# A change to a kernel

A Trainium2 kernel in Tile. Each change is traced through the code before it is run; then its result is given, and at the end why.

## The inputs

From the reference program:

~~~python
kernel_name = 'mk_gnn_preln_d4_gnn_r32_0f6624'
~~~

The reference program's inputs, by name, type and shape:

~~~text
x: float32 [3125, 128]
src: int32 [100000]
dst: int32 [100000]
edge_attr_64: float32 [100000, 64]
L0_gnn_Wself1: float32 [128, 128]
L0_gnn_Wneigh1: float32 [128, 128]
L0_gnn_b1: float32 [128]
L0_gnn_Wself2: float32 [128, 128]
L0_gnn_Wneigh2: float32 [128, 128]
L0_gnn_b2: float32 [128]
L0_gnn_Wself3: float32 [128, 128]
L0_gnn_Wneigh3: float32 [128, 128]
L0_gnn_b3: float32 [128]
L0_gnn_Wskip1: float32 [128, 128]
L0_gnn_Wskip2: float32 [128, 128]
L0_gnn_g1: float32 [128]
L0_gnn_beta1: float32 [128]
L0_gnn_g2: float32 [128]
L0_gnn_beta2: float32 [128]
L0_gnn_g3: float32 [128]
L0_gnn_beta3: float32 [128]
L0_gnn_a1: float32 []
L0_gnn_a2: float32 []
L0_gnn_a3: float32 []
L1_gnn_W: float32 [128, 128]
L1_gnn_b: float32 [128]
L2_gnn_W_gat: float32 [128, 128]
L2_gnn_att_src: float32 [128]
L2_gnn_att_dst: float32 [128]
L2_gnn_b_gat: float32 [128]
L2_gnn_W_l: float32 [128, 128]
L2_gnn_b_l: float32 [128]
L2_gnn_W_r: float32 [128, 128]
L3_gnn_W1: float32 [320, 256]
L3_gnn_b1: float32 [256]
L3_gnn_W2: float32 [256, 128]
L3_gnn_b2: float32 [128]
L3_gnn_U1: float32 [256, 256]
L3_gnn_b3: float32 [256]
L3_gnn_U2: float32 [256, 128]
L3_gnn_b4: float32 [128]
L3_gnn_gamma: float32 [128]
L3_gnn_beta: float32 [128]
~~~

## The kernel

This version passes the check below. Parts that the changes do not touch are left out, as marked.

~~~python
import math
from contextlib import ExitStack
import numpy as np
import concourse.bass as bass
from concourse import mybir
from concourse.bass import ds
from concourse.masks import make_identity
F32 = mybir.dt.float32
F32R = mybir.dt.float32r
BF16 = mybir.dt.bfloat16
F16 = mybir.dt.float16
I32 = mybir.dt.int32
U8 = mybir.dt.uint8
# ... lines 14 to 16 left out
ET = mybir.EngineType
PSUM = bass.MemoryType.PSUM
DRAM = bass.MemoryType.DRAM
N = 3125
D = 128
E = 100000
NP = 125
NT = 25
NE = 784
NR = 782
# ... lines 27 to 41 stand in the diff
RAW_AT = 3
E_BUFS = 4
AHEAD_E = 2
SHIFT = (35.0, 15.0)
SPREAD = 100.0
MAGIC = 12582912.0
EPS = 1e-5
AW = 3184
EW = max(m - d0 for d0, m, _ in PASSES) * NP
PW = max(d1 - m for _, m, d1 in PASSES) * NP
RW = max(d1 - d0 for d0, _, d1 in PASSES) * NP
BATCH = [(0, 2), (2, 4), (6, 4), (10, 4), (14, 4), (18, 4), (22, 3)]
NB = len(BATCH)
CH = [(t * NP, (t + n) * NP + (n % 2)) for t, n in BATCH]
PIECES = [(0, 3), (3, 5), (5, 7)]
LAST = 7
LAST6 = 7
# ... lines 59 to 88 left out
def tail_after():
    out = []
    for t0, n in TAIL[:-1]:
        r = math.sqrt((t0 + n) / NT)
        out.append(min(int((E * r + TAIL_SIGMA * math.sqrt(E * r * (1 - r))) / (128 * G3)), NG3 - 1))
    return out + [NG3 - 1]
TAIL_AFTER = tail_after()
NG = len(GROUPS)
def lo_engines():
    load, out = [0.0, 0.0, 0.0], []
    for _, g, w in GROUPS:
        load[2] += (62 + 9 * w) / 0.96 + 127
        for _ in range(g):
            load[2] += (66 + 9 * w / 4) / 0.96 + 120
            k = min(range(3), key=lambda j: load[j] + (489, 590, 170)[j])
            load[k] += (489, 590, 170)[k]
            out.append(k)
    return out
# ... lines 107 to 144 stand in the diff
        make_identity(nc, self.ident)
        self.eps = self.cp.tile([128, 1], F32, name="eps")
        nc.vector.memset(self.eps, EPS / 4)
        self.far = self.cp.tile([128, 1], F32, name="far")
        nc.vector.memset(self.far, 0.0)
        self.cnt3 = self.cp.tile([128, 1], F32, name="cnt3")
        self.flag = self.cp.tile([1, 1], I32, name="flag")
    def row(self, pool, name, n=D, parts=NP, src=None):
        t = pool.tile([parts, n], F32, name="r_" + name)
        self.nc.scalar.dma_start(t, row_bc(src if src is not None else self.T[name], parts))
# ... lines 155 to 159 left out
    def rsqrt(self, pool, v, n, eps):
        V = self.V
# ... lines 162 to 164 left out
        if eps is None:
# ... lines 166 to 175 left out
    def moments(self, pool, src, n):
        V = self.V
        st = pool.tile([NP, 4, 6], F32, name="st")
        mv = pool.tile([NP, 4, 2], F32, name="mv")
        for j in range(n):
            V.bn_stats(st[:, j, :], src[:, j, :])
# ... lines 182 to 184 left out
    def apply(self, pool, src, n, func, out, mv, rs):
        nm = pool.tile([NP, 4], F32, name="nm")
        self.V.scalar_tensor_tensor(nm[:, :n], mv[:, :n, 0], -1.0, rs[:, :n], op0=ALU.mult, op1=ALU.mult)
        for j in range(n):
            self.S.activation(out[:, j, :], src[:, j, :], func, scale=rs[:, j:j + 1], bias=nm[:, j:j + 1])
    def norm(self, pool, src, n, func, out, bits=False):
        mv = self.moments(pool, src, n)
        if bits:
# ... lines 193 to 206 stand in the diff
        w0i = self.cp.tile([1, NG], I32, name="w0i")
        nc.sync.dma_start(w0i, T["w0g"])
        with tc.tile_pool(name="ep", bufs=1, reuse_waits="tile") as ep, tc.tile_pool(name="ek", bufs=6, reuse_waits="tile") as ek, \
                tc.tile_pool(name="eps", bufs=4, reuse_waits="tile", space=PSUM) as eps:
            srci = ep.tile([128, NE], I32, name="srcb")
# ... lines 212 to 219 left out
            P.iota(io32, pattern=[[1, 512]], base=0, channel_multiplier=0)
# ... lines 221 to 232 left out
            for c0, c1 in ((0, 96), (96, NE)):
                sf, hi, q, nlo, k1, k2, wt, key = (f[n][:, c0:c1] for n in
# ... lines 235 to 253 left out
            q, nlo, wt, key = f["lo"], f["nlo"], f["wt"], f["key"]
# ... lines 255 to 257 left out
            for g, (i0, gn, w) in enumerate(GROUPS):
                if g % 8 == 0:
                    n = min(8, NG - g)
                    _, vals = nc.values_load_multi_w_load_instructions(
                        w0i[:, g:g + n], engines=[ET.DVE], min_val=0, max_val=N - 1,
                        skip_runtime_bounds_check_because="a destination is below N, and A is padded by the widest window")
                ps = eps.tile([126, 512], F32, name="ps")
# ... lines 265 to 281 left out
    def degrees(self):
        nc, V, S, cp = self.nc, self.V, self.S, self.cp
        self.deg = cp.tile([NT, NP], F32, name="deg")
        self.pmax = cp.tile([NT, 1], F32, name="pmax")
        self.dinv = cp.tile([NP, NT], F32, name="dinv")
        row = self.dp.tile([9, N], I32, name="degrow")
        nc.sync.dma_start(row, self.A[125:126, :, :N])
        self.inv_d = self.dp.tile([N], F32, name="inv_d")
        self.deg_d = self.dp.tile([N], F32, name="deg_d")
        with self.tc.tile_pool(name="dg", bufs=1, reuse_waits="tile") as dg, self.tc.tile_pool(name="dgp", bufs=1, reuse_waits="tile", space=PSUM) as dgp:
            t = dg.tile([NT, 9, NP], I32, name="t")
            nc.sync.dma_start(t, row.rearrange("h (t p) -> t h p", p=NP))
            V.tensor_reduce(self.pmax, t, axis=AX.XY, op=ALU.max)
            u = t.bitcast(U8).rearrange("t h (p b) -> t p h b", b=4)[:, :, :, :3]
            V.tensor_reduce(self.deg, u, axis=AX.XY, op=ALU.add)
            inv = dg.tile([NT, NP], F32, name="inv")
# ... lines 298 to 301 left out
            ps = dgp.tile([NP, 512], F32, name="ps")
            self.PE.transpose(ps[:, :NT], self.deg, self.ident[:NT, :NT])
            S.activation(self.dinv, ps[:, :NT], AF.Sqrt, bias=1.0)
            V.reciprocal(self.dinv, self.dinv)
    def tview(self, t, c0, c1):
# ... lines 307 to 441 stand in the diff
        self.nc.sync.dma_start(self.invr, row_bc(self.inv_d, 128))
    def dense_part(self):
        nc, tc, V, S, P, PE, T = self.nc, self.tc, self.V, self.S, self.P, self.PE, self.T
        nat = lambda d: d.rearrange("(t p) f -> p t f", p=NP)
        dram = lambda n: nat(self.dp.tile([N, D], F32, name=n + "_d"))
        with ExitStack() as st:
            self.A = st.enter_context(tc.tile_pool(name="Ap", bufs=1, reuse_waits="tile")).tile([126, 9, AW], I32, name="A")
            self.x1_d, self.x2_d, self.x3_d, self.h1_d, self.h3_d = map(dram, ("x1", "x2", "x3", "h1", "h3"))
            self.hg_d, self.hgat_d = dram("hg"), dram("hgat")
            self.sk_d = [dram("sk0"), dram("sk1")]
            self.pa_d = self.dp.tile([N, HID], F32, name="pa_d")
            self.pb_d = self.dp.tile([N + W3, HID], F32, name="pb_d")
            self.ad_d = self.dp.tile([N], F32, name="ad_d")
            self.asd = self.cp.tile([NP, NT, 2], F32, name="asd")
            x_in = nat(T["x"])
            self.build()
            self.degrees()
            s1 = ExitStack()
# ... lines 460 to 466 stand in the diff
            self.ndp = en("ndp", 1, space=PSUM)
            aps = en("aps", 1, space=PSUM)
            self.agg = [aps.tile([128, 512], F32, name=f"agg{c}") for c in range(NB)]
            def bc(r, n):
                return r.unsqueeze(1).to_broadcast([NP, n, D])
            def weights(names):
                out = []
                for k, name in enumerate(names):
                    v = T[name]
                    if len(v.shape) == 2:
                        out.append(wp.tile([D, D], F32, name=f"w{k}"))
                        nc.sync.dma_start(out[-1], v)
                    else:
                        out.append(wp.tile([NP, v.shape[0]], F32, name=f"w{k}"))
                        nc.sync.dma_start(out[-1], row_bc(v, NP))
                return out
            wsk = []
            for i in (1, 2):
                wsk.append(cw.tile([D, D], F32, name=f"wsk{i}"))
                nc.sync.dma_start(wsk[-1], T[f"L0_gnn_Wskip{i}"])
            def load(src, b, name, **kw):
                t0, n = BATCH[b]
                x = sp.tile([NP, 4, D], F32, name=name, **(kw or dict(bufs=2)))
                nc.sync.dma_start(x[:, :n, :], src[:, t0:t0 + n, :])
                return x
            def store(dst, b, x):
                t0, n = BATCH[b]
                nc.sync.dma_start(dst[:, t0:t0 + n, :], x[:, :n, :])
            def product(pairs, n):
                ps = self.bank()
                for j in range(n):
# ... lines 498 to 504 stand in the diff
                t0, n = BATCH[b]
                x = load(x_in, b, "xa")
                yield 2.5
                h = sp.tile([NP, 4, D], F32, name="h")
# ... lines 509 to 534 stand in the diff
            layer = {}
            def second(b, aggT, hT):
                t0, n = BATCH[b]
                k = load(self.sk_d[0], b, "xa")
# ... lines 539 to 554 stand in the diff
                x = load(x_in, b, "xa")
# ... lines 556 to 567 stand in the diff
                if 4 not in layer:
                    W1, Wg, bw = weights(["L1_gnn_W", "L2_gnn_W_gat", "L1_gnn_b"])
                    att = cw.tile([128, 2], F32, name="att")
                    nc.sync.dma_start(att[:, 0:1], T["L2_gnn_att_src"].unsqueeze(1))
                    nc.sync.dma_start(att[:, 1:2], T["L2_gnn_att_dst"].unsqueeze(1))
                    ps = self.bank()
                    PE.transpose(ps[:, 0, :], Wg, self.ident)
                    wgT = wp.tile([D, D], F32, name="w1")
                    V.tensor_copy(wgT, ps[:, 0, :])
                    ps = self.bank()
                    PE.matmul(ps[:, 0, :2], wgT, att, start=True, stop=True)
                    Wx = cw.tile([128, D + 2], F32, name="Wx")
                    P.tensor_copy(Wx[:, :D], Wg)
                    V.tensor_copy(Wx[:, D:], ps[:, 0, :2])
# ... lines 582 to 618 stand in the diff
            for n in ("x2", "x3"):
                if n in self.dbg:
                    nc.sync.dma_start(nat(self.dbg[n]), getattr(self, n + "_d"))
    def gat(self):
        nc, tc, V, S, P, PE, T = self.nc, self.tc, self.V, self.S, self.P, self.PE, self.T
        as_, ad = self.asd[:, :, 0], self.asd[:, :, 1]
        pin = tc.keep_in_program_order
        with ExitStack() as st:
            en = lambda name, bufs, **k: st.enter_context(tc.tile_pool(name=name, bufs=bufs, reuse_waits="tile", **k))
            g0, gy, g1, gb = en("g0", 1), en("gy", 2), en("g1", 1), en("gb", E_BUFS)
            gps, gacc = en("gps", 1, space=PSUM), en("gacc", 7, space=PSUM)
            hg = g1.tile([NP, NT, D], F32, name="hg")
            crow = g1.tile([NP, N], F32, name="crow")
            for i, (d0, _, d1) in enumerate(PASSES):
                q = nc.sync if i else P
                q.dma_start(crow[:, d0 * NP:d1 * NP], row_bc(self.ad_d[d0 * NP:d1 * NP], NP))
                if i == 0:
                    for t0, t1 in ((0, 6), (6, 14), (14, NT)):
                        (P if t0 == 0 else nc.sync).dma_start(hg[:, t0:t1, :], self.hg_d[:, t0:t1, :])
            hgs = g0.tile([NP, NT, D + 1], F32, name="hgs")
            sm = {n: g1.tile([NP, NT], F32, name="sm_" + n) for n in ("b", "amax", "m", "u", "w", "nw", "e2", "pself")}
            bg = self.row(g1, "L2_gnn_b_gat")
            bank = lambda: gps.tile([NP, 4, 128], F32, name="tp")
# ... lines 642 to 651 left out
            on = g1.tile([2, NP], F32, name="on")
# ... lines 653 to 691 left out
            def edges(d0, m, d1, acc, t, ep):
# ... lines 693 to 695 left out
                for d in range(d1 - d0):
                    last = d % 3 == 2 or d == d1 - d0 - 1
# ... lines 698 to 700 left out
            def finish(d0, d1, r, acc):
                final = d0 == PASSES[-1][0]
# ... lines 703 to 719 left out
                G = V if final else P
# ... lines 721 to 762 left out
            before = iter(())
            factors(PASSES[0][0], PASSES[0][2])
            for k, (d0, m, d1) in enumerate(PASSES):
                r = gb.tile([NP, RW], F32, name="r", bufs=2)[:, :(d1 - d0) * NP]
                acc = [gacc.tile([NP, 3, D + 1], F32, name="acc") for _ in range(d0, d1, 3)]
                ready = []
                for i in range(NT + AHEAD_E):
# ... lines 770 to 772 left out
                    if k == len(PASSES) - 1 and i == NT - 1:
                        for _ in before:
                            pass
                        before = finish(d0, d1, r, acc)
# ... lines 777 to 783 left out
                if k < len(PASSES) - 1:
                    for _ in before:
                        pass
                    before = finish(d0, d1, r, acc)
# ... lines 788 to 792 left out
    def windows(self, pool):
        nc, P, T = self.nc, self.P, self.T
        H = NE // 4
# ... lines 796 to 800 left out
        P.iota(ip, pattern=[[0, 1]], base=-64, channel_multiplier=1)
        P.iota(io, pattern=[[1, W3]], base=0, channel_multiplier=0)
        P.tensor_copy(ipf, ip)
        P.tensor_copy(iof, io)
        P.tensor_copy(w3f, w3b)
        P.tensor_scalar(col, w3f, ipf, None, op0=ALU.add)
        nc.sync.dma_start(self.win_d[:, NE:], e[:, NG3 + 1:])
        for i in range(0, NE, H):
            key = pool.tile([128, H], F32, name="key")
            dsti = key.bitcast(I32)
            nc.sync.dma_start(dsti, T["dstT"][:, i:i + H])
            P.tensor_copy(key, dsti)
            k = key.rearrange("p (g c) -> p g c", c=G3)
            w = w3f[:, i // G3:(i + H) // G3]
            P.tensor_tensor(k, k, w.unsqueeze(2).to_broadcast([128, H // G3, G3]), op=ALU.subtract)
            nc.sync.dma_start(self.win_d[:, i:i + H], key)
    def mean_part(self):
        nc, tc, V, S, P, PE, T = self.nc, self.tc, self.V, self.S, self.P, self.PE, self.T
        nat2 = lambda d: d.rearrange("(t p) f -> p t f", p=NP)
        self.srci = self.ctx.enter_context(tc.tile_pool(name="srcp", bufs=1, reuse_waits="tile", side="right")).tile([128, NE], I32, name="srci")
        s1 = ExitStack()
        en = lambda name, bufs, **k: s1.enter_context(tc.tile_pool(name=name, bufs=bufs, reuse_waits="tile", **k))
# ... lines 823 to 829 stand in the diff
        self.agg = [aps.tile([128, 512], F32, name=f"agg{c}") for c in range(NB)]
        Wl, Wr = self.mat(wp, "L2_gnn_W_l"), self.mat(wp, "L2_gnn_W_r")
        bl = self.row(wp, "L2_gnn_b_l")
        W1 = wp.tile([128, 2, HID], F32, name="W1")
        nc.sync.dma_start(W1, T["L3_gnn_W1"][:256].rearrange("(k p) n -> p k n", k=2))
        b1 = self.row(wp, "L3_gnn_b1", n=HID)
        nc.sync.dma_start(self.srci, T["srcT"])
        zz = sp.tile([NP, 4, D], F32, name="h").rearrange("p t f -> p (t f)")[:W3, :HID]
        P.memset(zz, 0.0)
        nc.sync.dma_start(self.pb_d[N:N + W3, :], zz)
        self.windows(en("win", 1))
        def prep(b, *_):
            t0, n = BATCH[b]
            h = sp.tile([NP, 4, D], F32, name="h")
            nc.sync.dma_start(h[:, :n, :], self.hgat_d[:, t0:t0 + n, :])
            yield 2.5
            return (yield from self.halves(h, n))
# ... lines 847 to 905 stand in the diff
            en = lambda name, bufs, **k: st.enter_context(tc.tile_pool(name=name, bufs=bufs, reuse_waits="tile", **k))
            wp = en("wp", 1)
            gp = en("gp", 4)
            zp = en("zp", 2, space=PSUM)
            qp = en("qp", 2, space=PSUM)
            self.tps = en("tps", 1, space=PSUM)
            self.tl = en("tl", 2)
            K = 64 + W3
            gsT = wp.tile([128, 2, A3W], F32, name="gsT")
            for c in range(0, A3W, 199):
                P.memset(gsT[:, :, c:c + 199], 0.0)
            w3i = wp.tile([1, NG3], I32, name="w3i")
            tc.keep_in_program_order(nc.sync.dma_start(w3i, T["w3g"]))
# ... lines 919 to 923 left out
            key = kf.rearrange("p (g c) -> p g c", c=G3)
# ... lines 925 to 929 left out
            got = {}
            def fetch(g):
                nt = min(G3, NR - g * G3)
# ... lines 933 to 946 left out
            for g in range(NG3):
                if g % 8 == 0:
                    n = min(8, NG3 - g)
                    why = "a destination is below N, and the rows and columns past N are padded"
                    _, vd = nc.values_load_multi_w_load_instructions(w3i[:, g:g + n], engines=[ET.DVE], min_val=0,
                                                                     max_val=N - 1, skip_runtime_bounds_check_because=why)
                    _, vs = nc.values_load_multi_w_load_instructions(w3i[:, g:g + n], engines=[ET.SP], min_val=0,
                                                                     max_val=N - 1, skip_runtime_bounds_check_because=why)
                nt = min(G3, NR - g * G3)
# ... lines 956 to 1012 left out
        V = self.V
# ... lines 1014 to 1022 left out
        for _ in range(3):
# ... lines 1024 to 1027 left out
    def tail(self, c, wt, gsT):
        nc, tc, V, S, P, PE, T = self.nc, self.tc, self.V, self.S, self.P, self.PE, self.T
        W2, U1, U2, b2, b3, b4, gam, bet = wt
        t0, n = TAIL[c]
        w, c0 = n * NP, t0 * NP
        tl, tps = self.tl, self.tps
        out = self.out.rearrange("(j q) f -> q j f", q=NP)
        bc = lambda r: r.unsqueeze(1).to_broadcast([NP, n, D])
        bank = lambda name: tps.tile([128, 512], F32, name=name)
# ... lines 1037 to 1043 left out
        ir = tl.tile([128, 512], F32, name="invr")
        nc.scalar.dma_start(ir[:, :w], row_bc(self.inv_d[c0:c0 + w], 128))
        hT = tl.tile([128, 4, NP], F32, name="hT")
        ps = quad(bank("ta"))
        self.transp(ps, h, n)
        self.evac_t(ps, n, hT)
        hTf = hT.rearrange("f t p -> f (t p)")
# ... lines 1051 to 1077 left out
        for _ in self.norm(tl, y, n, AF.Identity, y, bits=True):
# ... lines 1079 to 1084 left out
        V, PE = self.V, self.PE
        thr = gd.tile([1, NG3], F32, name="thr", bufs=1)
        at = [0] + [a + 1 for a in TAIL_AFTER[:-1]] + [NG3]
# ... lines 1088 to 1095 left out
        on = gd.tile([128, 1], F32, name="on", bufs=1)
        V.memset(on, 1.0)
        ps = self.tps.tile([128, 512], F32, name="ta")[:1, :]
# ... lines 1099 to 1105 left out
        V.tensor_tensor(w, w, thr, op=ALU.is_lt)
        V.tensor_reduce(f[:, 3:4], w, axis=AX.X, op=ALU.max)
        s = gd.tile([1, 1], F32, name="s", bufs=1)
        V.tensor_reduce(s, f, axis=AX.X, op=ALU.max)
        V.tensor_copy(self.flag, s)
    def general(self):
        nc, tc, V, S, P, PE, T = self.nc, self.tc, self.V, self.S, self.P, self.PE, self.T
        with ExitStack() as st:
            en = lambda name, bufs, **k: st.enter_context(tc.tile_pool(name=name, bufs=bufs, reuse_waits="tile", **k))
# ... lines 1115 to 1262 left out
                V.tensor_tensor(h, load(h1_d, i, D, "h1"), h, op=ALU.add)
# ... lines 1264 to 1293 left out
                at = sp.tile([NP, 2], F32, name="at")
# ... lines 1295 to 1368 left out
                V.tensor_copy(o, mm([(hT, big["W1"][:, 0, :])], HID))
                put(pa_d, i, o)
                o = sp.tile([NP, HID], F32, name="o7")
                V.tensor_tensor(o, mm([(hT, big["W1"][:, 1, :])], HID), R["L3_gnn_b1"], op=ALU.add)
# ... lines 1373 to 1406 left out
def emit(nc, tc, T, out, dbg=None):
    with ExitStack() as ctx:
        net = Net(ctx, nc, tc, T, out, dbg)
        net.dense_part()
        net.messages()
        v = nc.values_load(net.flag, min_val=0, max_val=1, skip_runtime_bounds_check_because="it is a comparison's 0 or 1")
        with tc.If(v > 0):
            net.general()
# ... lines 1415 to 1421 left out
    src = np.zeros(EP, np.int32)
    dst = np.full(EP, -100000, np.int32)
# ... lines 1424 to 1427 left out
    first = np.zeros(NE, np.int64)
# ... lines 1429 to 1443 left out
def kernel(**inputs):
# ... lines 1445 to 1449 left out
    T = {n: nc.dram_tensor(f"in_{n}_dram", a.shape, mybir.dt.from_np(a.dtype), kind="ExternalInput").ap()
# ... lines 1451 to 1456 left out
~~~

## The check

Each version is built for the chip and then run in the instruction-level simulator with its race detector on. The run must end, and the outputs must be finite and agree with the reference within bounds. A version can fail by a data race, a semaphore race, a deadlock, NaN or inf, wrong values, a read of memory that it has not written, or a refusal by the build. The simulator fills memory that was never written with NaN and refuses most reads of bytes that still belong to an earlier tile. Tile gives a tile its slot at its first write; tiles of one tag take their slots in the order in which the code first writes them, while other ready work may be reordered; a deadlock over slots is found when the kernel is built.

## Change 1, to the kernel above

~~~diff
--- before.py
+++ after.py
@@ -27,15 +27,17 @@
 EP = NE * 128
 HID = 256
 LOOK = 3
+AF_BUFS = 4
+LAT = 0.2
+AF_FIRST = 0.0
+LIVE = 2
+AGG_BUFS = 4
 SP_BUFS = 3
-ON_V = (0, 1, 2, 3, 4, 5, 6)
-EVAC_V = (0, 1, 3, 5)
-EVAC_V6 = (0,)
-EVAC_LAG = 1.0
 V_MORE = 0.0
+P_MORE = 0.0
 GA_BUFS = 8
 AHEAD3 = 3
-RING = 13
+RING = 12
 PASSES = [(0, 6, 12), (12, 18, 25)]
 SOURCES = list(range(NT))
 PE_LAG = 3
@@ -107,38 +109,88 @@
 LO_ENGINE = lo_engines()
 class Flow:
     def __init__(self):
-        self.now, self.live, self.n = 0.0, [], 0
-    def add(self, chain):
-        c = [self.now, self.n, chain]
+        self.busy = dict(V=0.0, S=0.0, P=0.0, PE=0.0)
+        self.t, self.last, self.live, self.waiting, self.n = 0.0, None, [], [], 0
+        self.free_at, self.taken = {}, set()
+    def issue(self, engine, cost):
+        if self.last not in (None, engine):
+            self.t += LAT
+        self.last = engine
+        self.t = self.busy[engine] = max(self.busy[engine], self.t) + cost
+    def ends(self, engine, cost):
+        return max(self.busy[engine], self.t) + cost
+    def at(self, t):
+        self.t, self.last = t, None
+    def add(self, chain, holds=False, after=0.0):
+        c = [self.t + after, self.n, chain, holds, False]
         self.n += 1
-        self.live.append(c)
+        if holds and sum(k[3] for k in self.live) >= LIVE:
+            self.waiting.append(c)
+        else:
+            self.live.append(c)
         return c
+    def ready(self, c):
+        return max(c[0], min(self.free_at.values())) if c[4] else c[0]
+    def first(self):
+        return min(((self.ready(c), c[1], c) for c in self.live), default=None, key=lambda x: x[:2])
     def step(self, c):
-        self.now = max(self.now, c[0])
-        dt = next(c[2], None)
-        if dt is None:
+        self.at(self.ready(c))
+        end = object()
+        more = next(c[2], end)
+        for k in self.taken:
+            self.free_at[k] = self.t + LAT
+        self.taken = set()
+        if more is end:
             self.live.remove(c)
+            if c[3] and self.waiting:
+                self.live.append(self.waiting.pop(0))
+                self.live[-1][0] = max(self.live[-1][0], self.t)
         else:
-            c[0] = self.now + dt
-    def go(self, dt):
-        self.now += dt
-        while True:
-            ready = [c for c in self.live if c[0] <= self.now]
-            if not ready:
-                return
-            self.step(min(ready, key=lambda c: c[:2]))
+            c[0] = self.t + LAT + (more if isinstance(more, float) else 0.0)
+            c[4] = more == "bank"
+    def done(self, c):
+        return c not in self.live and c not in self.waiting
     def until(self, c):
-        while c in self.live:
-            self.step(min(self.live, key=lambda c: c[:2]))
+        while not self.done(c):
+            self.step(self.first()[2])
     def drain(self):
         while self.live:
-            self.step(min(self.live, key=lambda c: c[:2]))
+            self.step(self.first()[2])
 def row_bc(ap, n):
     return ap.partition_broadcast(n)
+class Engine:
+    def __init__(self, net, key, engine):
+        self.net, self.key, self.engine = net, key, engine
+    def __getattr__(self, name):
+        f = getattr(self.engine, name)
+        if name == "dma_start":
+            return f
+        def emit(*a, **k):
+            i = f(*a, **k)
+            if self.net.flow is not None:
+                self.net.tc.keep_in_program_order(i)
+                self.net.flow.issue(self.key, self.cost(name, *a, **k))
+            return i
+        return emit
+    def cost(self, name, out, *a, **k):
+        n = math.prod(out.shape[1:])
+        if self.key == "PE":
+            return n / 2400 * (1 if name == "matmul" and a[0].dtype == F32R else 2 if name == "transpose" else 4)
+        if self.key == "S":
+            return 0.09 + 0.83e-3 * n + 0.093 * sum(not isinstance(k.get(x, 0.0), float) for x in ("scale", "bias"))
+        if self.key == "P":
+            return 0.15 + 2.1e-3 * n
+        if name in ("tensor_copy", "tensor_scalar"):
+            return 0.07 + 0.52e-3 * n * (2 if a and a[0].space == PSUM else 1) + (0.12 if n < 20 else 0.0)
+        if name == "bn_stats":
+            return 0.2
+        return (0.13 if name == "scalar_tensor_tensor" else 0.07) + 1.04e-3 * n + (0.12 if n < 20 else 0.0)
 class Net:
     def __init__(self, ctx, nc, tc, T, out, dbg):
         self.ctx, self.nc, self.tc, self.T, self.out, self.dbg = ctx, nc, tc, T, out, dbg or {}
-        self.V, self.S, self.P, self.PE = nc.vector, nc.scalar, nc.gpsimd, nc.tensor
+        self.flow = None
+        self.V, self.S, self.P, self.PE = (
+            Engine(self, k, e) for k, e in (("V", nc.vector), ("S", nc.scalar), ("P", nc.gpsimd), ("PE", nc.tensor)))
         self.cp = ctx.enter_context(tc.tile_pool(name="cp", bufs=1, reuse_waits="tile"))
         self.dp = ctx.enter_context(tc.tile_pool(name="dp", bufs=1, reuse_waits="tile", space=DRAM))
         self.ident = self.cp.tile([128, 128], F32, name="ident")
@@ -193,14 +245,14 @@
             rs = self.vrsqrt(pool, mv[:, :n, 1], n, EPS)
         else:
             rs = self.rsqrt(pool, mv[:, :, 1], n, EPS)
-        yield 0.3 * n + 1.2
+        yield
         self.apply(pool, src, n, func, out, mv, rs)
-        yield 0.4 * n + 0.2
+        yield
     def transp(self, ps, h, n):
         for j in range(n):
             self.PE.transpose(ps[:, j, :NP], h[:, j, :], self.ident[:NP, :NP])
     def evac_t(self, ps, n, out):
-        self.S.activation(out[:, :n, :], ps[:, :n, :NP], AF.Copy)
+        self.copy(out[:, :n, :], ps[:, :n, :NP])
     def build(self):
         nc, tc, V, S, P, T = self.nc, self.tc, self.V, self.S, self.P, self.T
         A = self.A
@@ -307,135 +359,150 @@
         k, h = divmod(t, 9)
         v = self.A[:NP, h, c0:c1].bitcast(U8).rearrange("p (c b) -> p c b", b=4)
         return v[:, :, k]
-    def aggregate(self, flow, need, used, done, order, seq):
-        V, S, PE = self.V, self.S, self.PE
-        load = [0.0, 0.0]
-        def add(t, nt, a, b):
-            c0, c1 = CH[a][0], CH[b - 1][1]
-            w = c1 - c0
-            parts = [need(t + i) for i in range(nt)]
-            af = self.afp.tile([NP, 1250], F32R, name="af")[:, :nt * w].rearrange("p (t w) -> p t w", t=nt)
-            k, h = divmod(t, 9)
-            v = self.A[:NP, h:h + nt, c0:c1].bitcast(U8).rearrange("p t (c b) -> p t c b", b=4)[:, :, :, k]
-            cost = (0.065 + 0.53e-3 * nt * w + V_MORE, 0.094 + 0.833e-3 * nt * w)
-            e = 0 if load[0] + cost[0] <= load[1] + cost[1] else 1
-            load[e] += cost[e]
-            if e:
-                S.activation(af, v, AF.Copy)
-            else:
-                V.tensor_copy(af, v)
-            for c in range(a, b):
-                for i in range(nt):
-                    for j, p in enumerate(parts[i]):
-                        PE.matmul(self.agg[c][:, :CH[c][1] - CH[c][0]], p,
-                                  af[:, i, CH[c][0] - c0:CH[c][1] - c0],
-                                  start=(t + i == seq[0] and j == 0), stop=(t + i == seq[-1] and j == 1))
-            flow.go(nt * w * 2 / 2400)
-        last = LAST if len(self.phases) > 1 else LAST6
-        pairs, i = [], NT - last
+    def copy(self, out, in_):
+        n, f = math.prod(out.shape[1:]), self.flow
+        v, s = 0.07 + 0.52e-3 * n * (2 if in_.space == PSUM else 1), 0.09 + 0.83e-3 * n
+        if f is not None and f.ends("V", v + V_MORE) <= f.ends("S", s):
+            self.V.tensor_copy(out, in_)
+        else:
+            self.S.activation(out, in_, AF.Copy)
+    def evac(self, b, scaled):
+        t0, n = BATCH[b]
+        w, c0, f = n * NP, t0 * NP, self.flow
+        o = self.aggp.tile([128, 500], F32, name="aggT", bufs=AGG_BUFS)[:, :w]
+        if not scaled:
+            self.copy(o, self.agg[b][:, :w])
+        elif f.ends("V", 0.07 + 1.04e-3 * w) <= max(f.ends("S", 0.09 + 0.83e-3 * w) + LAT, f.busy["P"]) + 0.15 + 2.1e-3 * w + P_MORE:
+            self.V.tensor_tensor(o, self.agg[b][:, :w], self.invr[:, c0:c0 + w], op=ALU.mult)
+        else:
+            self.S.activation(o, self.agg[b][:, :w], AF.Copy)
+            self.P.tensor_tensor(o, o, self.invr[:, c0:c0 + w], op=ALU.mult)
+        return o
+    def layers(self, phases, last, first=0):
+        flow = self.flow = Flow()
+        flow.free_at, self.free = {None: 0.0}, {None: None}
+        turn = [(b + first) % NB for b in range(NB)]
+        seq = [t for b in turn for t in range(BATCH[b][0], sum(BATCH[b]))]
+        batch = {t: b for b, (t0, n) in enumerate(BATCH) for t in range(t0, t0 + n)}
+        def run(phase, before):
+            r = dict(got=[None] * NB, sums=[None] * NB, at=[0.0] * NB, chain={}, evac={}, freed=[0.0] * NB)
+            def whole(b):
+                p = before and (before["sums"][b], before["got"][b][2])
+                r["got"][b] = yield from phase(b, *(p or (None, None)))
+                r["at"][b] = flow.t + LAT
+            def start(b):
+                if b not in r["chain"]:
+                    r["chain"][b] = flow.add(whole(b), True)
+            r["start"] = start
+            return r
+        count = LAST if len(phases) > 1 else LAST6
+        pairs, i = [], NT - count
         while i < NT:
             n = 2 if i + 1 < NT and seq[i + 1] == seq[i] + 1 and seq[i] % 9 < 8 else 1
             pairs.append((seq[i], n))
             i += n
-        for t in seq[:-last]:
-            for a, b in PIECES:
-                add(t, 1, a, b)
-            used(t)
-        for c in order:
-            for t, n in pairs:
-                add(t, n, c, c + 1)
-            done(c)
-        for t in seq[-last:]:
-            used(t)
-    def evac(self, b, scaled):
-        t0, n = BATCH[b]
-        w, c0 = n * NP, t0 * NP
-        o = self.aggp.tile([128, w], F32, name=f"aggT{b}")
-        if scaled and b in self.evac_v:
-            self.V.tensor_tensor(o, self.agg[b][:, :w], self.invr[:, c0:c0 + w], op=ALU.mult)
-        elif scaled:
-            self.S.activation(o, self.agg[b][:, :w], AF.Copy)
-            self.P.tensor_tensor(o, o, self.invr[:, c0:c0 + w], op=ALU.mult)
-        elif b % 2:
-            self.V.tensor_copy(o, self.agg[b][:, :w])
-        else:
-            self.S.activation(o, self.agg[b][:, :w], AF.Copy)
-        return o
-    def layers(self, phases, last, first=0):
-        flow = self.flow = Flow()
-        self.phases = phases
-        self.free = [None]
-        turn = [(b + first) % NB for b in range(NB)]
-        seq = [t for b in turn for t in range(BATCH[b][0], sum(BATCH[b]))]
-        runs = []
-        def run(phase, before):
-            r = dict(got=[None] * NB, sums=[None] * NB, chain={})
-            def whole(b):
-                p = before and (before["sums"][b], before["got"][b][2])
-                r["got"][b] = yield from phase(b, *(p or (None, None)))
-            def start(b):
-                if b not in r["chain"]:
-                    r["chain"][b] = flow.add(whole(b))
-            r["start"] = start
-            return r
-        cur = run(phases[0][0], None)
+        plan = [(t, 1, a, b) for t in seq[:-count] for a, b in PIECES]
+        plan += [(t, n, c, c + 1) for c in range(NB) for t, n in pairs]
+        todo, af, end = plan * len(phases), [], []
+        def convert_at():
+            m = len(af)
+            if m == len(todo) or m - AF_BUFS >= len(end):
+                return math.inf
+            return end[m - AF_BUFS] + LAT if m >= AF_BUFS else 0.0
+        def convert():
+            flow.at(convert_at())
+            t, nt, a, b = todo[len(af)]
+            c0, c1 = CH[a][0], CH[b - 1][1]
+            w = c1 - c0
+            o = self.afp.tile([NP, 1250], F32R, name="af")[:, :nt * w].rearrange("p (t w) -> p t w", t=nt)
+            k, h = divmod(t, 9)
+            v = self.A[:NP, h:h + nt, c0:c1].bitcast(U8).rearrange("p t (c b) -> p t c b", b=4)[:, :, :, k]
+            self.copy(o, v)
+            af.append((o, flow.t + LAT))
+        def advance(chains, at):
+            k = len(end)
+            while True:
+                wait = len(af) <= k or not all(map(flow.done, chains))
+                t = math.inf if wait else max([flow.busy["PE"], af[k][1]] + [f() for f in at])
+                c, f = convert_at() - AF_FIRST, flow.first()
+                g = f[0] if f else math.inf
+                if min(c, g) >= t:
+                    assert not wait
+                    return t
+                if c <= g:
+                    convert()
+                else:
+                    flow.step(f[2])
+        cur, old = run(phases[0][0], None), None
         for b in turn[:LOOK]:
             cur["start"](b)
         for i, (_, scaled) in enumerate(phases):
             final = i == len(phases) - 1
             nxt = run(last if final else phases[i + 1][0], cur)
-            evacs = []
-            def batch(t):
-                return next(k for k, (t0, n) in enumerate(BATCH) if t0 <= t < t0 + n)
-            def used(t, cur=cur):
-                self.used.remove(cur["got"][batch(t)][1] + t - BATCH[batch(t)][0])
-            def need(t, cur=cur):
-                b = batch(t)
-                at = turn.index(b)
-                for k in turn[at:at + LOOK]:
-                    cur["start"](k)
-                flow.until(cur["chain"][b])
-                hl, p, _ = cur["got"][b]
-                p += t - BATCH[b][0]
-                return [hl[:, p, 0, :], hl[:, p, 1, :]]
-            def done(c, cur=cur, nxt=nxt, scaled=scaled, final=final, evacs=evacs):
-                def chain():
-                    yield EVAC_LAG
-                    cur["sums"][c] = self.evac(c, scaled)
-                    if final:
-                        self.free.append(self.agg[c])
-                    yield 0.8
-                    if final or c < LOOK:
-                        nxt["start"](c)
-                evacs.append(flow.add(chain()))
-            self.aggregate(flow, need, used, done, range(NB), seq)
-            for e in evacs:
-                flow.until(e)
-            cur = nxt
+            for t, nt, a, b in plan:
+                src = sorted({batch[t + j] for j in range(nt)})
+                k = turn.index(src[-1])
+                for j in turn[k:k + LOOK]:
+                    cur["start"](j)
+                chains, at = [cur["chain"][j] for j in src], [lambda j=j: cur["at"][j] for j in src]
+                if t == seq[0] and old:
+                    chains += [old["evac"][c] for c in range(a, b)]
+                    at += [lambda c=c: old["freed"][c] for c in range(a, b)]
+                flow.at(advance(chains, at))
+                o, c0 = af[len(end)][0], CH[a][0]
+                for c in range(a, b):
+                    for j in range(nt):
+                        hl, p, _ = cur["got"][batch[t + j]]
+                        p += t + j - BATCH[batch[t + j]][0]
+                        for k in range(2):
+                            self.PE.matmul(self.agg[c][:, :CH[c][1] - CH[c][0]], hl[:, p, k, :],
+                                           o[:, j, CH[c][0] - c0:CH[c][1] - c0],
+                                           start=(t + j == seq[0] and k == 0), stop=(t + j == seq[-1] and k == 1))
+                end.append(flow.t)
+                if b == NB:
+                    for j in range(nt):
+                        self.used.remove(cur["got"][batch[t + j]][1] + t + j - BATCH[batch[t + j]][0])
+                if t + nt - 1 == seq[-1]:
+                    def chain(c=a, r=cur, follow=nxt, scaled=scaled, final=final):
+                        r["sums"][c] = self.evac(c, scaled)
+                        r["freed"][c] = flow.t + LAT
+                        if final:
+                            self.free[c], flow.free_at[c] = self.agg[c], flow.t + LAT
+                        if final or c < LOOK:
+                            follow["start"](c)
+                        yield
+                    cur["evac"][a] = flow.add(chain(), after=LAT)
+            old, cur = cur, nxt
         flow.drain()
     def bank(self):
-        self.free.append(self.free.pop(0))
-        t = self.free[-1]
-        if t is None:
+        f = self.flow
+        k = min(self.free, key=lambda k: f.t if k in f.taken else f.free_at[k])
+        if k not in f.taken:
+            f.t = max(f.t, f.free_at[k])
+        f.taken.add(k)
+        if k is None:
             return self.ndp.tile([128, 4, 128], F32, name="nd")
-        return t.rearrange("p (a b) -> p a b", a=4)
+        return self.free[k].rearrange("p (a b) -> p a b", a=4)
     def halves(self, h, n):
-        for tries in range(100):
+        for tries in range(200):
             p = next((p for p in range(RING - n + 1) if not self.used & set(range(p, p + n))), None)
             if p is not None:
                 break
-            yield 0.5
+            yield 0.3
         assert p is not None, "the ring holds too few batches"
         self.used |= set(range(p, p + n))
+        self.copy(self.ring[:, p:p + n, 0, :], h[:, :n, :])
+        yield "bank"
+        t = self.flow.t
+        self.V.tensor_tensor(self.ring[:, p:p + n, 1, :], h[:, :n, :], self.ring[:, p:p + n, 0, :], op=ALU.subtract)
+        done = self.flow.t
+        self.flow.at(t)
         hT = self.htp.tile([128, 4, NP], F32, name="hT")
         ps = self.bank()
         self.transp(ps, h, n)
-        self.flow.now += 0.055 * n
-        self.S.activation(self.ring[:, p:p + n, 0, :], h[:, :n, :], AF.Copy)
         self.evac_t(ps, n, hT)
-        yield 1.0
-        self.V.tensor_tensor(self.ring[:, p:p + n, 1, :], h[:, :n, :], self.ring[:, p:p + n, 0, :], op=ALU.subtract)
-        yield 0.7
+        self.flow.t = max(self.flow.t, done)
+        yield
         return self.ring, p, hT
     def load_inv(self, pool):
         self.invr = pool.tile([128, N], F32, name="invr")
@@ -460,7 +527,7 @@
             en = lambda name, bufs, **k: s1.enter_context(tc.tile_pool(name=name, bufs=bufs, reuse_waits="tile", **k))
             cw, self.htp, self.aggp = en("cw", 1), en("htp", NB + 1), en("aggp", 1)
             self.ring, self.used = en("hlp", 1).tile([NP, RING, 2, D], F32R, name="ring"), set()
-            self.afp = en("afp", 3)
+            self.afp = en("afp", AF_BUFS)
             self.load_inv(en("invp", 1))
             wp = en("wp", 2)
             sp = en("sp", SP_BUFS)
@@ -498,7 +565,6 @@
                     for k, (x, w) in enumerate(pairs):
                         PE.matmul(ps[:NP, j, :w.shape[1]], x[:, j * NP:(j + 1) * NP], w,
                                   start=(k == 0), stop=(k == len(pairs) - 1))
-                self.flow.now += n * len(pairs) * 0.215
                 return ps[:NP, :n, :]
             flat = lambda hT: hT.rearrange("f t p -> f (t p)")
             def first(b, *_):
@@ -509,26 +575,27 @@
                 yield from self.norm(sp, x, n, AF.Relu, h)
                 out = yield from self.halves(h, n)
                 for i in range(2):
-                    k = sp.tile([NP, 4, D], F32, name="sk", bufs=1)
-                    S.activation(k[:, :n, :], product([(flat(out[2]), wsk[i])], n), AF.Copy)
+                    yield "bank"
+                    k = sp.tile([NP, 4, D], F32, name="y")
+                    self.copy(k[:, :n, :], product([(flat(out[2]), wsk[i])], n))
                     store(self.sk_d[i], b, k)
-                    yield 1.0
                 return out
             def sage(i, b, aggT, hT):
                 if i not in layer:
                     layer[i] = weights([f"L0_gnn_{k}{i}" for k in ("Wself", "Wneigh", "b", "g", "beta", "a")])
                 Ws, Wn, bias, gam, bet, al = layer[i]
                 t0, n = BATCH[b]
+                yield "bank"
                 y = sp.tile([NP, 4, D], F32, name="y")
                 V.tensor_tensor(y[:, :n, :], product([(flat(hT), Ws), (aggT, Wn)], n), bc(bias, n), op=ALU.add)
-                yield 0.2 * n + 0.5
+                yield
                 h = sp.tile([NP, 4, D], F32, name="h")
                 yield from self.norm(sp, y, n, AF.Identity, h)
-                on_v = b in ON_V
-                G = V if on_v else P
+                f = self.flow
+                G = V if f.ends("V", 0.14 + 2.08e-3 * n * D) <= f.ends("P", 0.3 + 4.2e-3 * n * D) + P_MORE else P
                 G.tensor_tensor(h[:, :n, :], h[:, :n, :], bc(gam, n), op=ALU.mult)
                 G.tensor_tensor(h[:, :n, :], h[:, :n, :], bc(bet, n), op=ALU.add)
-                yield (0.17 if on_v else 0.3) * 2 * n + 0.4
+                yield
                 V.tensor_scalar(y[:, :n, :], h[:, :n, :], 0.0, al, op0=ALU.min, op1=ALU.mult)
                 V.scalar_tensor_tensor(h[:, :n, :], h[:, :n, :], 0.0, y[:, :n, :], op0=ALU.max, op1=ALU.add)
                 return h
@@ -539,16 +606,19 @@
                 h = yield from sage(1, b, aggT, hT)
                 store(self.h1_d, b, h)
                 V.tensor_tensor(k[:, :n, :], k[:, :n, :], h[:, :n, :], op=ALU.add)
-                yield 0.45 * n
+                yield
                 return (yield from self.halves(k, n))
             def third(b, aggT, hT):
                 t0, n = BATCH[b]
                 k = load(self.sk_d[1], b, "xa")
                 h1 = load(self.h1_d, b, "sk", bufs=1)
+                yield 2.5
+                t = self.flow.t
+                P.tensor_tensor(k[:, :n, :], k[:, :n, :], h1[:, :n, :], op=ALU.add)
+                self.flow.at(t)
                 h = yield from sage(2, b, aggT, hT)
-                P.tensor_tensor(k[:, :n, :], k[:, :n, :], h1[:, :n, :], op=ALU.add)
                 V.tensor_tensor(k[:, :n, :], k[:, :n, :], h[:, :n, :], op=ALU.add)
-                yield 0.45 * n
+                yield
                 return (yield from self.halves(k, n))
             def fourth(b, aggT, hT):
                 t0, n = BATCH[b]
@@ -556,12 +626,12 @@
                 h = yield from sage(3, b, aggT, hT)
                 V.tensor_tensor(x[:, :n, :], x[:, :n, :], h[:, :n, :], op=ALU.add)
                 store(self.x1_d, b, x)
-                yield 0.45 * n
+                yield
                 h = sp.tile([NP, 4, D], F32, name="h")
                 yield from self.norm(sp, x, n, AF.Relu, h)
                 V.tensor_tensor(h[:, :n, :], h[:, :n, :],
                                 self.dinv[:, t0:t0 + n].unsqueeze(2).to_broadcast([NP, n, D]), op=ALU.mult)
-                yield 0.2 * n
+                yield
                 return (yield from self.halves(h, n))
             def fifth(b, aggT, hT):
                 t0, n = BATCH[b]
@@ -582,37 +652,37 @@
                     layer[4] = W1, Wx, bw
                 W1, Wx, bw = layer[4]
                 x = load(self.x1_d, b, "xa")
+                yield "bank"
                 y = sp.tile([NP, 4, D], F32, name="y")
                 ps = product([(flat(hT), W1), (aggT, W1)], n)
                 for j in range(n):
                     V.scalar_tensor_tensor(y[:, j, :], ps[:, j, :], self.dinv[:, t0 + j:t0 + j + 1],
                                            bw, op0=ALU.mult, op1=ALU.add)
-                yield 0.45 * n + 0.3
+                yield
                 S.activation(y[:, :n, :], y[:, :n, :], AF.Tanh)
-                yield 0.1 * n + 0.3
+                yield
                 V.tensor_tensor(x[:, :n, :], x[:, :n, :], y[:, :n, :], op=ALU.add)
                 store(self.x2_d, b, x)
                 h = sp.tile([NP, 4, D], F32, name="h")
                 yield from self.norm(sp, x, n, AF.Relu, h, bits=True)
+                yield "bank"
                 ps = self.bank()
                 self.transp(ps, h, n)
                 hT = self.htp.tile([128, 4, NP], F32, name="hT")
                 self.evac_t(ps, n, hT)
-                yield 0.9
                 y = sp.tile([NP, 4, D], F32, name="y")
                 for j0 in range(0, n, 2):
                     m = min(2, n - j0)
+                    yield "bank"
                     ps = self.bank().rearrange("p a b -> p (a b)")[:NP, :2 * D + 4].rearrange("p (j f) -> p j f", j=2)
                     for j in range(m):
                         PE.matmul(ps[:, j, :], hT[:, j0 + j, :], Wx, start=True, stop=True)
-                    self.flow.now += m * 0.22
                     V.tensor_copy(self.asd[:, t0 + j0:t0 + j0 + m, :], ps[:, :m, D:])
                     S.activation(y[:, j0:j0 + m, :], ps[:, :m, :D], AF.Copy)
-                    yield 0.6
                 store(self.hg_d, b, y)
                 nc.sync.dma_start(self.ad_d[t0 * NP:(t0 + n) * NP].rearrange("(t p) -> p t", p=NP), self.asd[:, t0:t0 + n, 1])
-            self.evac_v = EVAC_V
             self.layers([(first, True), (second, True), (third, True), (fourth, False)], fifth)
+            self.flow = None
             s1.close()
             self.gat()
             self.mean_part()
@@ -823,7 +893,7 @@
         self.aggp, wp = en("aggp", 1), en("wp", 1)
         self.load_inv(en("invp", 1))
         self.ring, self.used = en("hlp", 1).tile([NP, RING, 2, D], F32R, name="ring"), set()
-        self.htp, self.afp = en("htp", NB + 1), en("afp", 3)
+        self.htp, self.afp = en("htp", NB + 1), en("afp", AF_BUFS)
         sp = en("sp", 2)
         self.ndp = en("ndp", 1, space=PSUM)
         aps = en("aps", 1, space=PSUM)
@@ -847,59 +917,58 @@
         later = [None] * NB
         def sixth(b, aggT, hT):
             t0, n = BATCH[b]
-            x = sp.tile([NP, 4, D], F32, name="xa", bufs=3)
+            x = sp.tile([NP, 4, D], F32, name="xa")
             nc.sync.dma_start(x[:, :n, :], self.x2_d[:, t0:t0 + n, :])
+            yield "bank"
             ps = self.bank()
             hTf = hT.rearrange("f t p -> f (t p)")
             for j in range(n):
                 PE.matmul(ps[:NP, j, :], hTf[:, j * NP:(j + 1) * NP], Wr, start=True, stop=False)
                 PE.matmul(ps[:NP, j, :], aggT[:, j * NP:(j + 1) * NP], Wl, start=False, stop=True)
-            self.flow.now += 0.43 * n
-            y = sp.tile([NP, 4, D], F32, name="y")
+            y = sp.tile([NP, 4, D], F32, name="y", bufs=3)
             V.tensor_tensor(y[:, :n, :], ps[:NP, :n, :], bl.unsqueeze(1).to_broadcast([NP, n, D]), op=ALU.add)
-            yield 0.2 * n + 0.4
+            yield
             q = sp.tile([NP, D], F32, name="q")
             ss = sp.tile([NP, 4], F32, name="ss")
             for j in range(n):
                 S.activation(q, y[:, j, :], AF.Square, accum_out=ss[:, j:j + 1])
-            yield 0.3 * n + 0.2
+            yield
             V.tensor_scalar(ss[:, :n], ss[:, :n], 1e-24, None, op0=ALU.max)
             rs = self.rsqrt(sp, ss, n, None)
             for j in range(n):
                 V.scalar_tensor_tensor(x[:, j, :], y[:, j, :], rs[:, j:j + 1], x[:, j, :], op0=ALU.mult, op1=ALU.add)
             nc.sync.dma_start(self.x3_d[:, t0:t0 + n, :], x[:, :n, :])
-            yield 0.45 * n + 1.3
+            yield
             h = sp.tile([NP, 4, D], F32, name="h")
             yield from self.norm(sp, x, n, AF.Relu, h)
             nc.scalar.dma_start(self.h3_d[:, t0:t0 + n, :], h[:, :n, :])
+            yield "bank"
             ps = self.bank()
             self.transp(ps, h, n)
             hT = self.htp.tile([128, 4, NP], F32, name="hT")
             self.evac_t(ps, n, hT)
             later[b] = hT
-            yield 1.0
             yield from self.project(b, hT, W1, 0, None, self.pa_d, sp)
-        self.evac_v = EVAC_V6
         self.layers([(prep, True)], sixth)
         for b in range(NB):
             self.flow.add(self.project(b, later[b], W1, 1, b1, self.pb_d, sp))
         self.flow.drain()
+        self.flow = None
         s1.close()
     def project(self, b, hT, W1, k, bias, dst, sp):
         t0, n = BATCH[b]
-        o = self.afp.tile([NP, 1250], F32, name="af")[:, :4 * HID].rearrange("p (j f) -> p j f", j=4)
         for j0 in range(0, n, 2):
             m = min(2, n - j0)
+            yield "bank"
+            o = sp.tile([NP, 4, D], F32, name="y", bufs=3).rearrange("p a b -> p (a b)").rearrange("p (a b) -> p a b", a=2)
             ps = self.bank().rearrange("p a b -> p (a b)").rearrange("p (a b) -> p a b", a=2)
             for j in range(m):
                 self.PE.matmul(ps[:NP, j, :], hT[:, j0 + j, :], W1[:, k, :], start=True, stop=True)
-            self.flow.now += 0.43 * m
             if bias is None:
-                self.S.activation(o[:, j0:j0 + m, :], ps[:NP, :m, :], AF.Copy)
+                self.copy(o[:, :m, :], ps[:NP, :m, :])
             else:
-                self.V.tensor_tensor(o[:, j0:j0 + m, :], ps[:NP, :m, :], bias.unsqueeze(1).to_broadcast([NP, m, HID]), op=ALU.add)
-            yield 0.9
-        self.nc.scalar.dma_start(dst[:N].rearrange("(t p) f -> p t f", p=NP)[:, t0:t0 + n, :], o[:, :n, :])
+                self.V.tensor_tensor(o[:, :m, :], ps[:NP, :m, :], bias.unsqueeze(1).to_broadcast([NP, m, HID]), op=ALU.add)
+            self.nc.scalar.dma_start(dst[:N].rearrange("(t p) f -> p t f", p=NP)[:, t0 + j0:t0 + j0 + m, :], o[:, :m, :])
     def messages(self):
         nc, tc, V, S, P, PE, T = self.nc, self.tc, self.V, self.S, self.P, self.PE, self.T
         with ExitStack() as st:
~~~

### Trace

1. The hunks in order.
- Constants: `AF_BUFS = 4`, `LIVE = 2`, `AGG_BUFS = 4`, `RING` 13 to 12.
- `Flow`: emission by estimated time; at most `LIVE` holding chains are live. `Engine` pins each compute instruction in program order while `flow` is set.
- `norm`, `evac_t`: bare yields; the copy goes to V or S.
- `copy`, `evac`, `layers`, `bank`, `halves`: one tag `aggT` with 4 slots, `af` converted ahead of use, banks chosen by `free_at`, ring writes moved before the transposes.
- `afp`: 4 bufs.
- `first` to `fifth`: skip tile moves from tag `sk` to `y`; the Pool add in `third` moves earlier; `yield "bank"` added.
- `mean_part`: `xa` 2 bufs, `y` 3 bufs; `project` writes a `y` tile per pair and stores per pair.

2. Plan. With `first=0`, `seq` is 0..24 and `count` is 7. `pairs` starts at 18: (18,2), (20,2), (22,2), (24,1); 18, 20, 22 mod 9 are 0, 2, 4, all below 8. The plan has 54 + 28 = 82 entries per phase. `CH[6]` is (2750, 3126). `PIECES` widths are 1250, 1000, 876 and a pair reaches 1000, inside the 1250 columns of `af`. `start` falls on tile 0, k = 0 once per bank; `stop` falls on entry (24,1,c,c+1). `used.remove` runs at `b == NB`: piece (5,7) for tiles 0..17, c = 6 for 18..24, after their last matmuls.

3. `af` slots. `convert_at` returns `inf` while `m - AF_BUFS >= len(end)`, so convert m is emitted only after the matmuls of entry m-4, the readers of its slot. The pinned order holds no cycle here. The `project` tiles have left this tag.

4. `agg` reuse. At `t == seq[0] and old`, `chains += [old["evac"][c] ...]` makes `advance` finish those evacuations before the next `start=True` matmul is emitted. In the final phase `self.free[c]` is set after `self.evac(c, scaled)`, so `bank()` hands out a bank only once it has been read.

5. Can `bank()` give a bank with unread data? Two calls in one step return the same key when only `None` exists. For `None` each call makes a new `nd` tile. In `fifth` the weight block transposes, copies to `wgT`, then takes a bank again, reading each result before the next call. `product`, `halves` and `project` each read `ps` in the step that wrote it. No result crosses a yield.

6. Are four `aggT` slots enough in phases 1 to 3? All seven evacuations of a phase are emitted at its end, as chains without `holds`. `follow["start"](c)` runs only for `c < LOOK`, that is 0, 1, 2. Chains 3..6 start from `turn[k:k + LOOK]` inside the next plan:
- tile 0 (k = 0) starts 0..2;
- tile 2 (k = 1) starts 3;
- tile 6 starts 4.

The last reader of `aggT` number c is `product([(flat(hT), Ws), (aggT, Wn)], n)` in chain c. Evac 4 needs the slot of evac 0, evac 5 that of 1, evac 6 that of 2, so evac 6 needs chain 2's product.

7. Order of evac 6 against chain 2. With `LIVE = 2`, chains 0 and 1 are live and chain 2 sits in `waiting` until one ends. The four entries for one bank cost about (3 × 4 + 2) × 500/2400 ≈ 2.9 µs of estimate, since `a[0]` is the F32R ring. Evac 0 falls at about T, evac 6 at about T + 16 µs. Chain 0 (n = 2) runs product (4 × 0.21 µs), add, norm, two multiplies, PReLU, add and `halves`, with `LAT` between engines and competition from converts: about 8 to 12 µs. Chain 2 then goes live before T + 16 and emits its product two steps later. Chain 0's product precedes evac 4 (T + 11) and chain 1's precedes evac 5. The margin is a few microseconds of estimate. If evac 6 came first on V or S, it would wait on later PE matmuls, and a cycle needs those to wait on the blocked engine; the `nd` release by a V read could supply that.

8. Can chains 0 and 1 end before evac 6? Both call `halves`, which needs ring positions. During the last 28 entries tiles 18..24 are still in `used`: 7 positions, batch 5 (4 wide) and batch 6 (3 wide), freed only at c = 6. With `RING = 12`, five remain, and batch 0 needs 2 contiguous, batch 1 needs 4. Only one of the two fits.

9. Ring placement in phase 0. Batch 0 takes 0-1, batch 1 takes 2-5, batch 2 takes 6-9. Batch 3 starts at tile 2 with 0-1 freed and 10-11 free; it needs four, and gets 0-3 after tiles 2 and 3 free positions 2 and 3. Batch 4 starts at tile 6, with 4-5 free and batch 2 freeing 6, 7: it takes 4-7. Batch 5 starts at tile 10: 8-11 are free, unless 0-3 are first; the search succeeds at once on reaching `halves`, at 8-11 while batch 3 is still partly held, or 0-3 if later. Batch 6 starts at tile 14 with 0-3 free: 0-2. At the end 8-11 and 0-2 are held, 3-7 free. Batch 0 takes 3-4 and ends, which releases chain 2. Batch 1 spins until c = 6 frees the ring, about 12 µs at most, 40 tries of 0.5 µs against 200. `advance` returns once the yielded time passes the PE time, so the plan progresses and the assert is not met.

10. Final phase. All seven chains start, two live. Evac 6 again needs chain 2's product; `fifth` and `sixth` use no ring. `fifth` for chain 0 holds the weight block and one norm less than `fourth`, about 10 µs. In `mean_part` chain 0 of `sixth` includes `project`, about 12 µs. Banks 0.. are free then, so a late product writes an `agg` bank already evacuated; its inputs `hT`, `aggT` 2 and weights are older, and matmuls complete in order, so a stalled evac 6 still resolves.

11. `sp` tags against two live chains. In `sixth`, `xa` has 2 bufs, one per chain. `h` with 2 bufs: one per chain. `y` with 3: a chain's first `y` is dead before `project`. In `third`, `sk` has one buf and its Pool reader now comes one yield after the load, before `sage`. Chain 1's load waits only for that add, whose inputs are DMAs. In `fourth` each chain holds two `h` in turn, the first dead after the add to `x`. `htp` has 8 slots: seven `hT` held, each freed by its product before that chain allocates.

12. Space and operands. `aggT` falls from 12500 to 8000 bytes, the ring loses 1024, `af` gains 5000: net −524 in the dense part. `mean_part` drops one `xa` and adds one `y`. V now writes F32R ring halves and reads PSUM with one tensor input; Pool touches only SBUF (`o`, `invr`, `h`, `k`). The project tile views 512 columns as 2 × 256 = `HID`; n = 3 stores m = 2 then 1. `rsqrt` lines are left out.

13. Weighing. No fault is certain. The likeliest is a slot deadlock on `aggT` at evac 6, found at build; next a builder refusal from the pinned order or the ring assert. The riskiest access is the write of `aggT` 6 into slot 2, closed when chain 0 ends and `self.waiting.pop(0)` releases chain 2 ahead of it. The forecast is a pass, with moderate confidence.

Verdict before the run: it passes the check (chance of passing: 62 in 100).

### Result

The version deadlocked.

~~~text
DeadlockException: Deadlock detected!
Tile xa_7796 (needed by I-7797, InstDMACopy from kernel.py::557) is waiting for a slot of tag 'xa' (without tag= or offset=, a tile's tag is its name) of pool 'sp' (bufs=2); all of that tag's slots are held by xa_7498, xa_7707.
Tile aggT_7692 (needed by I-7693, InstTensorTensor from kernel.py::169) is waiting for a slot of tag 'aggT' (without tag= or offset=, a tile's tag is its name) of pool 'aggp' (bufs=4); all of that tag's slots are held by aggT_7523, aggT_7567, aggT_7617, aggT_7651.
If the tiles on a line above must be live at the same time, raise bufs= for their tag or give some of them another tag.
  line 1522, in kernel: with tile.TileContext(nc) as tc:
~~~

## Trying a fix

Steps 6 and 7 found it: likely `aggT_7692` is evacuation 6, 7523 to 7651 are 2 to 5, and chain 2 loads `xa_7707` only afterwards. `xa_7796` waits behind them. A repair must hold each evacuation until a slot's reader is emitted; more slots cost SBUF.

~~~diff
--- before.py
+++ after.py
@@ -382,4 +382,5 @@
         flow = self.flow = Flow()
         flow.free_at, self.free = {None: 0.0}, {None: None}
+        self.held = 0
         turn = [(b + first) % NB for b in range(NB)]
         seq = [t for b in turn for t in range(BATCH[b][0], sum(BATCH[b]))]
@@ -465,4 +466,7 @@
                 if t + nt - 1 == seq[-1]:
                     def chain(c=a, r=cur, follow=nxt, scaled=scaled, final=final):
+                        while self.held >= AGG_BUFS:
+                            yield 0.3
+                        self.held += 1
                         r["sums"][c] = self.evac(c, scaled)
                         r["freed"][c] = flow.t + LAT
@@ -589,4 +593,5 @@
                 y = sp.tile([NP, 4, D], F32, name="y")
                 V.tensor_tensor(y[:, :n, :], product([(flat(hT), Ws), (aggT, Wn)], n), bc(bias, n), op=ALU.add)
+                self.held -= 1
                 yield
                 h = sp.tile([NP, 4, D], F32, name="h")
@@ -656,4 +661,5 @@
                 y = sp.tile([NP, 4, D], F32, name="y")
                 ps = product([(flat(hT), W1), (aggT, W1)], n)
+                self.held -= 1
                 for j in range(n):
                     V.scalar_tensor_tensor(y[:, j, :], ps[:, j, :], self.dinv[:, t0 + j:t0 + j + 1],
@@ -926,4 +932,5 @@
                 PE.matmul(ps[:NP, j, :], hTf[:, j * NP:(j + 1) * NP], Wr, start=True, stop=False)
                 PE.matmul(ps[:NP, j, :], aggT[:, j * NP:(j + 1) * NP], Wl, start=False, stop=True)
+            self.held -= 1
             y = sp.tile([NP, 4, D], F32, name="y", bufs=3)
             V.tensor_tensor(y[:, :n, :], ps[:NP, :n, :], bl.unsqueeze(1).to_broadcast([NP, n, D]), op=ALU.add)
~~~

`held` counts sums whose product is not yet emitted, so a fifth `aggT` is written only after a reader of an older one stands ahead of it in the pinned order. Chain 2 can reach its product once chain 0 ends, which needs no evacuation 6. No tile grows. The remaining risks are shifted estimates that fragment the 12 ring positions and trip the assert, and a hidden second fault. A pass is more likely than not. Chance of passing: 73 in 100.

The patched version passed the check.

The run confirms that holding back evacuations removes the deadlock and that the ring assert stays quiet; it does not confirm the likely numbering of the tiles, and the patched version was not run on a chip. The patch cures the fault. The try's opening words go too far: step 6 asked about the slots, but step 7 forecast that they would suffice. Its "must" is also too strict: a tag per bank, as before the change, would remove the wait too, if other tiles made room for it, at 12500 bytes per partition against 8000. The patch gives up emitting an evacuation while four sums are unread, so that bank is freed later in the order. The decrements in `fifth` and `sixth` were not tested alone, and the printed code shows no other place to mend.

## Why change 1 failed

The rule comes from the code and the message: with compute pinned by `keep_in_program_order`, a write that waits for a slot deadlocks when the reader that frees the slot, or something that reader needs, is held behind the write. Emitting the reader first rules this out. Before the change `name=f"aggT{b}"` gave each bank its own tag, so evacuation c+4 never waited for the sum of bank c. The build finds the cycle; the Trainium skill, "PSUM — Partial Sum Buffer", calls the VectorE queue strict FIFO.

On a chip. The build stops while the instructions are being ordered, so no program exists and nothing reaches a chip.

The trace in hindsight. Step 6 asked the right question and step 7 closed it on guessed times: "Chain 2 then goes live before T + 16", with "about 8 to 12 µs" assumed, never run through `Flow`. In the failing version `flow.add(chain(), after=LAT)` carries no hold and no test. Step 7 even named the cycle, "the `nd` release by a V read could supply that", and dropped it. The `self.waiting.pop(0)` on which step 13 relies orders nothing against evac 6. Steps 8 and 9 showed chain 1 stuck in `halves` until c = 6, leaving chain 2 dependent on chain 0 alone; step 9 left batch 5's placement open. Its 40 tries do not match its 12 µs: a try costs 0.3 plus `LAT`, 0.5 µs, so 12 µs is 24 tries, still far below 200. Step 7's arithmetic: 14 matmuls cost 2.9 µs per 500-column bank but 2.2 µs for the 376 columns of bank 6, so evac 6 falls near T + 17. Its "two multiplies" are one multiply and one add in `sage`, at the same estimated cost. Step 10's "a stalled evac 6 still resolves" ignored the pinned order of the engine on which evac 6 stalls. The ring assert of step 13 stands in the patched version and is not met.

To carry over. When per-item tags are merged into one tag with fewer slots than items and instructions are pinned in program order, look for a line that emits the reader of slot c before the writer of c + bufs. A timing margin guessed by hand does not close that check; a guard in the ordering code, or the order that the code really emits, does.
